# A change to a kernel

A Trainium2 kernel in raw Bass for eight cores. Each change is traced through the code before it is run; then its result is given, and at the end why.

## The inputs

From the reference program:

~~~python
kernel_name = 'mk_seq_postln_d1_jaxref_1024_720e92'
def setup_inputs(seed: int = 0):
    np.random.seed(seed)
    _w = jnp.asarray
    def _L0_attn_setup():
        import jax, jax.numpy as jnp
        import numpy as np
        EPS_LAM = 1e-08
        LN_EPS = 1e-05
        def _linear_recurrence(lam, values):
            B, T, D = values.shape
            a = jnp.broadcast_to(lam[None, None, :], (B, T, D))
            def combine(e1, e2):
                a1, b1 = e1
                a2, b2 = e2
                return (a1 * a2, a2 * b1 + b2)
            _, h = jax.lax.associative_scan(combine, (a, values), axis=1)
            return h
        key = jax.random.key(seed)
        ks = jax.random.split(key, 8)
        B, T, D = (8, 8192, 1024)
        x = jax.random.normal(ks[0], (B, T, D), dtype=jnp.float32)
        log_lambda_raw = jax.random.normal(ks[1], (D,), dtype=jnp.float32) * 0.5 - 1.0
        Wb = jax.random.normal(ks[2], (D, D), dtype=jnp.float32) / np.sqrt(D)
        bb = jnp.zeros((D,), dtype=jnp.float32)
        Wc = jax.random.normal(ks[3], (D, D), dtype=jnp.float32) / np.sqrt(D)
        bc = jnp.zeros((D,), dtype=jnp.float32)
        gamma = jnp.ones((D,), dtype=jnp.float32)
        beta = jnp.zeros((D,), dtype=jnp.float32)
        return {'x': x, 'log_lambda_raw': log_lambda_raw, 'Wb': Wb, 'bb': bb, 'Wc': Wc, 'bc': bc, 'gamma': gamma, 'beta': beta}
    _L0_attn_in = _L0_attn_setup()
    def _L0_ffn_setup():
        import jax, jax.numpy as jnp
        import numpy as np
        INT8_MAX = 127.0
        def _absmax_scale(x, axes):
            amax = jnp.max(jnp.abs(x), axis=axes, keepdims=True)
            return jnp.maximum(amax, 1e-12) / INT8_MAX
        key = jax.random.key(seed)
        k1, k2 = jax.random.split(key)
        lhs = jax.random.normal(k1, (4, 8192, 1024), dtype=jnp.float32)
        rhs = jax.random.normal(k2, (1024, 1024), dtype=jnp.float32)
        return {'lhs': lhs, 'rhs': rhs}
    _L0_ffn_in = _L0_ffn_setup()
    _d = {
        "L0_attn_x": _L0_attn_in["x"],
        "L0_attn_log_lambda_raw": _L0_attn_in["log_lambda_raw"],
        "L0_attn_Wb": _L0_attn_in["Wb"],
        "L0_attn_bb": _L0_attn_in["bb"],
        "L0_attn_Wc": _L0_attn_in["Wc"],
        "L0_attn_bc": _L0_attn_in["bc"],
        "L0_attn_gamma": _L0_attn_in["gamma"],
        "L0_attn_beta": _L0_attn_in["beta"],
        "L0_ffn_rhs": _L0_ffn_in["rhs"],
    }
    _x0 = _d["L0_attn_x"]
    _d["L0_attn_x"] = jax.random.normal(jax.random.fold_in(jax.random.key(seed), 1), (8, 8192, 1024), dtype=_x0.dtype)
    del _x0
    return _d
~~~

## The kernel

This version passes the check below.

~~~python
import contextlib
import numpy as np
import concourse.bass as bass
import concourse.mybir as mybir
from concourse.bass_utils import run_bass_kernel_spmd
F32 = mybir.dt.float32
BF16 = mybir.dt.bfloat16
AF = mybir.ActivationFunctionType
OP = mybir.AluOpType
AX = mybir.AxisListType
C23 = 12582912.0
C52 = 6755399441055744.0
LN_EPS = 1e-5
D = 1024
NDT = D // 128
CT = 256
def build_nc(T=8192):
    NT = T // 128
    NCH = T // CT
    NH = 2 * NCH
    nc = bass.Bass("TRN2", target_bir_lowering=False)
    xd = nc.dram_tensor("x", [T, D], F32, kind="ExternalInput")
    xTd = nc.dram_tensor("xT", [NH, 128, 4 * CT], F32, kind="ExternalInput")
    wbTd = nc.dram_tensor("wbT", [4, 128, NDT * 256], F32, kind="ExternalInput")
    wcTd = nc.dram_tensor("wcT", [D, D], F32, kind="ExternalInput")
    rhsTd = nc.dram_tensor("rhsT", [D, D], F32, kind="ExternalInput")
    lrd = nc.dram_tensor("lraw", [128, NDT], F32, kind="ExternalInput")
    bbd = nc.dram_tensor("bb", [128, NDT], F32, kind="ExternalInput")
    bcd = nc.dram_tensor("bc", [D], F32, kind="ExternalInput")
    gad = nc.dram_tensor("gamma", [D], F32, kind="ExternalInput")
    bed = nc.dram_tensor("beta", [D], F32, kind="ExternalInput")
    yd = nc.dram_tensor("y", [T, D], F32, kind="ExternalOutput")
    with contextlib.ExitStack() as stk:
        E = stk.enter_context
        def sbt(name, shape, dt=F32):
            return E(nc.sbuf_tensor(name, shape, dt))
        def sems(names):
            return [E(nc.semaphore(n)) for n in names.split()]
        wbh = sbt("wbh", [128, NDT * D], BF16)
        wbl = sbt("wbl", [128, NDT * D], BF16)
        wch = sbt("wch", [128, NDT * D], BF16)
        wcl = sbt("wcl", [128, NDT * D], BF16)
        qrs = sbt("qrs", [128, NDT * D], BF16)
        gam = sbt("gam", [128, D])
        bet = sbt("bet", [128, D])
        bcr = sbt("bcr", [128, D])
        csr = sbt("csr", [128, D])
        XT = [sbt(f"XT{i}", [128, 4 * CT]) for i in range(2)]
        xh = [sbt(f"xh{i}", [128, NDT * CT], BF16) for i in range(2)]
        xl = [sbt(f"xl{i}", [128, NDT * CT], BF16) for i in range(2)]
        gS = sbt("gS", [128, NDT * CT])
        hh = [sbt(f"hh{i}", [128, NDT * CT], BF16) for i in range(2)]
        hl = [sbt(f"hl{i}", [128, NDT * CT], BF16) for i in range(2)]
        pool = sbt("pool", [128, 11 * D])
        qb = [sbt(f"qb{i}", [128, D], BF16) for i in range(2)]
        qT = [sbt(f"qT{i}", [128, D], BF16) for i in range(2)]
        junk = sbt("junk", [128, D], BF16)
        idf = sbt("idf", [128, 128])
        idb = sbt("idb", [128, 128], BF16)
        small = sbt("small", [128, 64])
        stats = [sbt(f"stats{p}", [128, 32]) for p in range(4)]
        def pl(i, n=1):
            return pool[:, i * D:(i + n) * D]
        X = [pl(0), pl(1), pl(6), pl(7)]
        Z = [pl(2), pl(3), pl(8), pl(9)]
        Tb, Aq, Ab = pl(4), pl(5), pl(10)
        ST = [pl(2, 2), pl(4, 2), pl(6, 2), pl(8, 2)]
        RS = [pl(j) for j in (10, 4, 5, 6, 7, 8, 9, 10)]
        def col(o, w=1):
            return small[:, o:o + w]
        lamc, omc, bbc, nbb, csc, ics = (col(8 * j, 8) for j in range(6))
        wS, wN, cxc, i127, eps = (col(48 + j) for j in range(5))
        SCI = {nm: j for j, nm in enumerate(
            ("szn0", "szn1", "mu1", "be1", "sq1", "va1", "rs1", "sr1", "mu2", "be2", "sq2", "va2", "rs2",
             "nm2", "am", "sro", "ivs", "sr2", "mu3", "be3", "sq3", "va3", "rs3", "nm3"))}
        def sc(i, nm):
            o = SCI[nm]
            return stats[i % 4][:, o:o + 1]
        ps1 = [E(nc.psum_tensor(f"psa{i}", [128, 512], F32)) for i in range(3)]
        ps2 = [E(nc.psum_tensor(f"psb{i}", [128, 512], F32)) for i in range(2)]
        ps3 = [E(nc.psum_tensor(f"psc{i}", [128, 512], F32)) for i in range(2)]
        psq = E(nc.psum_tensor("psq", [128, D], BF16))
        ld_lam, ld_bb, ld_g, ld_be, ld_bc = sems("ld_lam ld_bb ld_g ld_be ld_bc")
        ld_wb = sems("ld_wb0 ld_wb1 ld_wb2 ld_wb3 ld_wb4")
        ld_wc = sems("ld_wc0 ld_wc1 ld_wc2 ld_wc3")
        ld_r = sems("ld_r0 ld_r1 ld_r2 ld_r3 ld_r4 ld_r5 ld_r6 ld_r7")
        ld_xT = sems("ld_xT0 ld_xT1")
        ld_x = sems("ld_x0 ld_x1 ld_x2 ld_x3")
        st_y = sems("st_y0 st_y1 st_y2 st_y3")
        g_iota, v_id, v_set, a_lam, v_om, a_wh, v_wl, a_ch, v_cl = sems(
            "g_iota v_id v_set a_lam v_om a_wh v_wl a_ch v_cl")
        v_bb, p_bc, v_bc = sems("v_bb p_bc v_bc")
        v_mx, v_cs, a_rA, g_rc, v_rr, p_rt, a_rt, p_cs, v_csr = sems("v_mx v_cs a_rA g_rc v_rr p_rt a_rt p_cs v_csr")
        a_xh, g_xl, p_m1, v_scan, a_hh, g_hl = sems("a_xh g_xl p_m1 v_scan a_hh g_hl")
        g_xc, g_xb, p_m2, v_z, v_s1, v_t, a_s1, v_r1 = sems("g_xc g_xb p_m2 v_z v_s1 v_t a_s1 v_r1")
        v_s2, a_s2, a_nm2, a_n2, v_am, a_A, v_q, p_tq, a_qT = sems("v_s2 a_s2 a_nm2 a_n2 v_am a_A v_q p_tq a_qT")
        p_m3, v_t3, v_r2, v_s3, a_s3, a_nm3, a_y = sems("p_m3 v_t3 v_r2 v_s3 a_s3 a_nm3 a_y")
        def quarter(w, n, k0=0, k1=NDT):
            return w[:].rearrange("p (k f) -> p k f", k=NDT)[:, k0:k1, n * 256:(n + 1) * 256]
        def stq(n, k0=0, k1=NDT):
            return ST[n].rearrange("p (k f) -> p k f", k=NDT)[:, k0:k1, :]
        def wrow(w, k):
            return w[:, k * D:(k + 1) * D]
        def strow(k):
            return ST[k // 2][:, (k % 2) * D:(k % 2 + 1) * D]
        with nc.Block() as blk:
            @blk.sync
            def _(e):
                def load_xT(m):
                    if m >= 2:
                        e.wait_ge(a_xh, m - 1)
                        e.wait_ge(g_xl, m - 1)
                    e.dma_start(XT[m % 2][:], xTd.ap()[m]).then_inc(ld_xT[m % 2], 16)
                def load_x(i):
                    if i >= 4:
                        e.wait_ge(v_r1, i - 3)
                    e.dma_start(X[i % 4], bass.AP(xd, i * 128 * D, [[D, 128], [1, D]])).then_inc(ld_x[i % 4], 16)
                def load_wc(n):
                    e.wait_ge(v_wl, n + 1)
                    e.dma_start(ST[n].rearrange("p (k f) -> p k f", k=2),
                                bass.AP(wcTd, n * 256 * D, [[D, 128], [128 * D, 2], [1, D]])).then_inc(ld_wc[n], 16)
                def load_r(j):
                    if j == 7:
                        e.wait_ge(v_rr, 1)
                    elif j:
                        e.wait_ge(v_cl, (4, 4, 6, 6, 8, 8)[j - 1])
                    e.dma_start(RS[j], bass.AP(rhsTd, j * 128 * D, [[D, 128], [1, D]])).then_inc(ld_r[j], 16)
                load_xT(0)
                e.dma_start(ST[0][:, 0:1024], wbTd.ap()[0, :, 0:1024]).then_inc(ld_wb[0], 16)
                e.dma_start(ST[0][:, 1024:2048], wbTd.ap()[0, :, 1024:2048]).then_inc(ld_wb[4], 16)
                load_xT(1)
                for n in range(1, 4):
                    e.dma_start(ST[n], wbTd.ap()[n]).then_inc(ld_wb[n], 16)
                load_xT(2)
                load_xT(3)
                for n in range(4):
                    load_wc(n)
                load_r(0)
                e.dma_start(bcr[:], bass.AP(bcd, 0, [[0, 128], [1, D]])).then_inc(ld_bc, 16)
                load_x(0)
                for j in range(1, 4):
                    load_r(j)
                e.dma_start(bet[:], bass.AP(bed, 0, [[0, 128], [1, D]])).then_inc(ld_be, 16)
                e.dma_start(gam[:], bass.AP(gad, 0, [[0, 128], [1, D]])).then_inc(ld_g, 16)
                load_x(1)
                load_xT(4)
                for j in range(4, 8):
                    load_r(j)
                load_xT(5)
                for i in range(2, 4):
                    e.wait_ge(v_rr, i + 2)
                    load_x(i)
                for s in range(NT + 3):
                    if s + 6 < NH:
                        load_xT(s + 6)
                    if 4 <= s + 2 < NT:
                        load_x(s + 2)
                    if 0 <= s - 2 < NT:
                        i = s - 2
                        e.wait_ge(a_y, i + 1)
                        e.dma_start(bass.AP(yd, i * 128 * D, [[D, 128], [1, D]]), Z[i % 4]).then_inc(st_y[i % 4], 16)
                for r in range(4):
                    e.wait_ge(st_y[r], 16 * (NT // 4))
            @blk.gpsimd
            def _(e):
                e.iota(idf[:], [[1, 128]], channel_multiplier=0,
                       allow_small_or_imprecise_dtypes=True).then_inc(g_iota, 1)
                e.iota(junk[:, 0:128], [[0, 128]], channel_multiplier=1,
                       allow_small_or_imprecise_dtypes=True).then_inc(g_iota, 1)
                def x_lo(m):
                    c, h = m // 2, m % 2
                    e.wait_ge(a_xh, m + 1)
                    if c >= 2:
                        e.wait_ge(p_m1, 4 * (c - 2) + 4)
                    e.tensor_tensor(xl[c & 1][:, h * 1024:(h + 1) * 1024], XT[m % 2][:],
                                    xh[c & 1][:, h * 1024:(h + 1) * 1024], OP.subtract).then_inc(g_xl, 1)
                def rhs_clip(j):
                    e.wait_ge(a_rA, j + 1)
                    e.tensor_scalar(RS[j], RS[j], cxc, 127.0, OP.subtract, OP.min).then_inc(g_rc, 1)
                def x_rows(i):
                    e.wait_ge(ld_x[i % 4], 16 * (i // 4 + 1))
                    if i < 2:
                        e.wait_ge(v_bc, 2)
                        e.wait_ge(v_cl, 2)
                    elif i < 4:
                        e.wait_ge(v_rr, i + 4)
                    if i >= 4:
                        e.wait_ge(st_y[i % 4], 16 * (i // 4))
                    e.tensor_tensor(Z[i % 4], X[i % 4], bcr[:], OP.add).then_inc(g_xc, 1)
                    e.wait_ge(g_xc, i + 1)
                    if i == 0:
                        e.wait_ge(ld_be, 16)
                    e.tensor_tensor(X[i % 4], X[i % 4], bet[:], OP.add).then_inc(g_xb, 1)
                def h_lo(m):
                    c, h = m // 2, m % 2
                    e.wait_ge(a_hh, m + 1)
                    if c >= 2:
                        e.wait_ge(p_m2, 4 * c - 4)
                    e.tensor_tensor(hl[c & 1][:, h * 1024:(h + 1) * 1024], gS[:, h * 1024:(h + 1) * 1024],
                                    hh[c & 1][:, h * 1024:(h + 1) * 1024], OP.subtract).then_inc(g_hl, 1)
                x_lo(0)
                x_lo(1)
                for s in range(-2, NT):
                    if s == 0:
                        rhs_clip(0)
                        rhs_clip(1)
                    if s == 1:
                        rhs_clip(4)
                    if s == 2:
                        rhs_clip(7)
                    if 0 <= s < NT:
                        x_rows(s)
                    if s == 0:
                        rhs_clip(2)
                    if s + 4 < NH:
                        x_lo(s + 4)
                    if s == 1:
                        rhs_clip(5)
                    if s + 2 < NH:
                        h_lo(s + 2)
                    if s == 0:
                        rhs_clip(3)
                    if s == 1:
                        rhs_clip(6)
            @blk.tensor
            def _(e):
                def mm1(c, g):
                    p, n = c & 1, 4 * c + g
                    b = n % 3
                    if g == 0:
                        e.wait_ge(a_xh, 2 * c + 1)
                    if n >= 3:
                        e.wait_ge(v_scan, 2 * (n - 3) + 2)
                    idx = 0
                    for t, (wt, xt) in enumerate(((wbh, xh), (wbl, xh), (wbh, xl))):
                        if t == 1 and c == 0:
                            e.wait_ge(v_wl, g + 1)
                        if t == 2 and g == 0:
                            e.wait_ge(g_xl, 2 * c + 2)
                        for kk in range(NDT):
                            if t == 0 and kk % 4 == 0 and c == 0:
                                e.wait_ge(a_wh, 1 + kk // 4 if g == 0 else g + 2)
                            if t == 0 and kk == 4 and g == 0:
                                e.wait_ge(a_xh, 2 * c + 2)
                            for jo in range(2):
                                j = 2 * g + jo
                                ins = e.matmul(ps1[b][:, jo * CT:(jo + 1) * CT],
                                               wt[:, kk * D + j * 128: kk * D + (j + 1) * 128],
                                               xt[p][:, kk * CT:(kk + 1) * CT],
                                               start=(idx == 0), stop=(idx == 47))
                                idx += 1
                    ins.then_inc(p_m1, 1)
                def bias_row():
                    e.wait_ge(v_bb, 2)
                    for h in range(2):
                        idx = 0
                        for t, (bt, wt) in enumerate(((qT[0], wch), (qT[1], wch), (qT[0], wcl))):
                            for kk in range(NDT):
                                if h == 0 and t == 0:
                                    e.wait_ge(a_ch, kk + 1)
                                if h == 0 and t == 2:
                                    e.wait_ge(v_cl, kk + 1)
                                ins = e.matmul(ps3[h][:], bt[:, kk * 128:(kk + 1) * 128],
                                               wt[:, kk * D + h * 512: kk * D + (h + 1) * 512],
                                               start=(idx == 0), stop=(idx == 23))
                                idx += 1
                        ins.then_inc(p_bc, 1)
                def rhs_T(j):
                    e.wait_ge(v_rr, j + 1)
                    if j:
                        e.wait_ge(a_rt, j)
                    else:
                        e.wait_ge(v_id, 2)
                    for kk in range(NDT):
                        ins = e.transpose(psq[:, kk * 128:(kk + 1) * 128],
                                          qT[j % 2][:, kk * 128:(kk + 1) * 128], idb[:])
                    ins.then_inc(p_rt, 1)
                def scale_row():
                    e.wait_ge(v_cs, 16)
                    e.wait_ge(v_bc, 2)
                    for j in range(NDT):
                        ins = e.transpose(ps3[j // 4][:, (j % 4) * 128:(j % 4 + 1) * 128],
                                          csc[:, j:j + 1].broadcast_to([128, 128]), idf[:])
                    ins.then_inc(p_cs, 1)
                def mm2(i, h):
                    c = i // 2
                    p, to = c & 1, (i % 2) * 128
                    if i:
                        e.wait_ge(v_z, 2 * (i - 1) + h + 1)
                    if h == 0:
                        e.wait_ge(a_hh, 2 * c + 2)
                    idx = 0
                    for t, (ht, wt) in enumerate(((hh, wch), (hh, wcl), (hl, wch))):
                        if t == 2 and h == 0:
                            e.wait_ge(g_hl, 2 * c + 2)
                        for kk in range(NDT):
                            ins = e.matmul(ps2[h][:], ht[p][:, kk * CT + to: kk * CT + to + 128],
                                           wt[:, kk * D + h * 512: kk * D + (h + 1) * 512],
                                           start=(idx == 0), stop=(idx == 23))
                            idx += 1
                    ins.then_inc(p_m2, 1)
                def tq(i):
                    if i == 0:
                        e.wait_ge(a_rt, 8)
                    else:
                        e.wait_ge(a_qT, i)
                    e.wait_ge(v_q, i + 1)
                    for kk in range(NDT):
                        ins = e.transpose(psq[:, kk * 128:(kk + 1) * 128],
                                          qb[i % 2][:, kk * 128:(kk + 1) * 128], idb[:])
                    ins.then_inc(p_tq, 1)
                def mm3(i, h):
                    if i == 0:
                        e.wait_ge(v_csr, h + 1)
                    else:
                        e.wait_ge(v_t3, 2 * (i - 1) + h + 1)
                    e.wait_ge(a_qT, i + 1)
                    for kk in range(NDT):
                        ins = e.matmul(ps3[h][:], qT[i % 2][:, kk * 128:(kk + 1) * 128],
                                       qrs[:, kk * D + h * 512: kk * D + (h + 1) * 512],
                                       start=(kk == 0), stop=(kk == NDT - 1))
                    ins.then_inc(p_m3, 1)
                for s in range(-2, NT - 2):
                    if s > 2:
                        tq(s - 2)
                    c, h = (s + 2) // 2, s % 2
                    mm1(c, 2 * h)
                    if s == 1:
                        rhs_T(2)
                    if s == 2:
                        rhs_T(6)
                    mm1(c, 2 * h + 1)
                    if s == 1:
                        rhs_T(3)
                    if s == 2:
                        rhs_T(7)
                        scale_row()
                        tq(0)
                    if 0 <= s - 2:
                        mm3(s - 2, 0)
                        mm3(s - 2, 1)
                    if s == 0:
                        bias_row()
                    if 0 <= s:
                        mm2(s, 0)
                        if s < 2:
                            rhs_T(4 * s)
                        mm2(s, 1)
                        if s < 2:
                            rhs_T(4 * s + 1)
                for i in range(NT - 2, NT):
                    mm2(i, 0)
                    mm2(i, 1)
                for i in range(NT - 4, NT):
                    tq(i)
                    mm3(i, 0)
                    mm3(i, 1)
            @blk.vector
            def _(e):
                def w_lo(n):
                    e.wait_ge(a_wh, n + 2)
                    e.tensor_tensor(quarter(wbl, n), stq(n), quarter(wbh, n), OP.subtract).then_inc(v_wl, 1)
                def wc_lo(k):
                    e.wait_ge(a_ch, k + 1)
                    e.scalar_tensor_tensor(wrow(wcl, k), strow(k), omc[:, k:k + 1], wrow(wch, k),
                                           OP.mult, OP.subtract).then_inc(v_cl, 1)
                def rhs_max(j):
                    e.wait_ge(ld_r[j], 16)
                    e.tensor_reduce(csc[:, j:j + 1], RS[j], AX.X, OP.max,
                                    apply_absolute_value=True).then_inc(v_mx, 1)
                    e.wait_ge(v_mx, j + 1)
                    e.tensor_scalar(csc[:, j:j + 1], csc[:, j:j + 1], 1e-12, i127, OP.max, OP.mult).then_inc(v_cs, 1)
                    e.wait_ge(v_cs, 2 * j + 1)
                    e.reciprocal(ics[:, j:j + 1], csc[:, j:j + 1]).then_inc(v_cs, 1)
                def rhs_round(j):
                    e.wait_ge(g_rc, j + 1)
                    if j < 2:
                        e.wait_ge(p_bc, 2)
                    else:
                        e.wait_ge(p_rt, j - 1)
                    e.tensor_scalar(qT[j % 2][:], RS[j], -127.0, None, OP.max).then_inc(v_rr, 1)
                def scan(n):
                    c, g = n // 4, n % 4
                    e.wait_ge(p_m1, n + 1)
                    if c:
                        e.wait_ge(a_hh, 2 * (c - 1) + g // 2 + 1)
                        e.wait_ge(g_hl, 2 * (c - 1) + g // 2 + 1)
                        e.wait_ge(v_scan, 2 * (n - 4) + 2)
                    for jo in range(2):
                        j = 2 * g + jo
                        init = gS[:, j * CT + CT - 1: j * CT + CT] if c else nbb[:, j:j + 1]
                        e.tensor_tensor_scan(gS[:, j * CT:(j + 1) * CT],
                                             lamc[:, j:j + 1].broadcast_to([128, CT]),
                                             ps1[n % 3][:, jo * CT:(jo + 1) * CT],
                                             init, OP.mult, OP.add).then_inc(v_scan, 1)
                def z_evac(i, h):
                    e.wait_ge(p_m2, 2 * i + h + 1)
                    e.wait_ge(g_xc, i + 1)
                    zh = Z[i % 4][:, h * 512:(h + 1) * 512]
                    e.scalar_tensor_tensor(zh, ps2[h][:], 1.0, zh, OP.mult, OP.add,
                                           accum_out=sc(i, f"szn{h}")).then_inc(v_z, 1)
                def mean_bias(mu, be, vsem, n):
                    e.wait_ge(vsem, n)
                    e.scalar_tensor_tensor(be, mu, mu, eps, OP.mult, OP.subtract, reverse1=True).then_inc(vsem, 1)
                def norm1_t(i):
                    if i == 0:
                        e.wait_ge(v_rr, 2)
                    e.wait_ge(v_z, 2 * i + 2)
                    e.tensor_scalar(sc(i, "mu1"), sc(i, "szn0"), sc(i, "szn1"), -1.0 / D,
                                    OP.add, OP.mult).then_inc(v_s1, 1)
                    mean_bias(sc(i, "mu1"), sc(i, "be1"), v_s1, 2 * i + 1)
                    if i == 0:
                        e.wait_ge(ld_g, 16)
                    e.scalar_tensor_tensor(Tb, Z[i % 4], sc(i, "mu1"), gam[:], OP.add, OP.mult).then_inc(v_t, 1)
                def norm1_r(i):
                    e.wait_ge(v_t, i + 1)
                    e.wait_ge(a_s1, 3 * i + 3)
                    e.wait_ge(g_xb, i + 1)
                    e.scalar_tensor_tensor(Z[i % 4], Tb, sc(i, "rs1"), X[i % 4], OP.mult, OP.add,
                                           accum_out=sc(i, "sr1")).then_inc(v_r1, 1)
                    e.wait_ge(v_r1, i + 1)
                    e.tensor_scalar(sc(i, "mu2"), sc(i, "sr1"), -1.0 / D, None, OP.mult).then_inc(v_s2, 1)
                    mean_bias(sc(i, "mu2"), sc(i, "be2"), v_s2, 2 * i + 1)
                def absmax(i):
                    e.wait_ge(a_n2, i + 1)
                    e.tensor_reduce(sc(i, "am"), Z[i % 4], AX.X, OP.max, apply_absolute_value=True).then_inc(v_am, 1)
                    e.wait_ge(v_am, 3 * i + 1)
                    e.tensor_scalar(sc(i, "sro"), sc(i, "am"), 1e-12, i127, OP.max, OP.mult).then_inc(v_am, 1)
                    e.wait_ge(v_am, 3 * i + 2)
                    e.reciprocal(sc(i, "ivs"), sc(i, "sro")).then_inc(v_am, 1)
                def q_round(i):
                    e.wait_ge(a_A, i + 1)
                    if i >= 2:
                        e.wait_ge(p_tq, i - 1)
                    e.tensor_scalar(qb[i % 2][:], Aq, cxc, None, OP.subtract).then_inc(v_q, 1)
                def mm3_evac(i):
                    for h in range(2):
                        e.wait_ge(p_m3, 2 * i + h + 1)
                        if h == 0:
                            e.wait_ge(v_am, 3 * i + 2)
                            e.wait_ge(v_csr, 2)
                            e.wait_ge(v_rr, 8)
                        e.scalar_tensor_tensor(Ab[:, h * 512:(h + 1) * 512], ps3[h][:], sc(i, "sro"),
                                               csr[:, h * 512:(h + 1) * 512], OP.mult, OP.mult).then_inc(v_t3, 1)
                    e.wait_ge(v_t3, 2 * i + 2)
                    e.wait_ge(a_A, i + 1)
                    e.scalar_tensor_tensor(Z[i % 4], Ab, 1.0, Z[i % 4], OP.mult, OP.add,
                                           accum_out=sc(i, "sr2")).then_inc(v_r2, 1)
                    e.wait_ge(v_r2, i + 1)
                    e.tensor_scalar(sc(i, "mu3"), sc(i, "sr2"), -1.0 / D, None, OP.mult).then_inc(v_s3, 1)
                    mean_bias(sc(i, "mu3"), sc(i, "be3"), v_s3, 2 * i + 1)
                e.memset(wS, 1.0).then_inc(v_set, 1)
                e.memset(i127, 127.0).then_inc(v_set, 1)
                e.memset(eps, LN_EPS).then_inc(v_set, 1)
                e.wait_ge(v_set, 3)
                e.reciprocal(i127, i127).then_inc(v_set, 1)
                e.tensor_scalar(wS, wS, C52, C52, OP.add, OP.subtract).then_inc(v_set, 1)
                e.wait_ge(v_set, 5)
                e.tensor_scalar(wN, wS, -1.0, 1.0, OP.mult, OP.add).then_inc(v_set, 1)
                e.tensor_scalar(cxc, wS, C52, C23, OP.mult, OP.bypass).then_inc(v_set, 1)
                e.wait_ge(v_set, 7)
                e.scalar_tensor_tensor(cxc, wN, C23, cxc, OP.mult, OP.add).then_inc(v_set, 1)
                e.wait_ge(g_iota, 2)
                e.tensor_tensor(idf[:], idf[:], junk[:, 0:128], OP.is_equal).then_inc(v_id, 1)
                e.wait_ge(v_id, 1)
                e.tensor_copy(idb[:], idf[:]).then_inc(v_id, 1)
                w_lo(0)
                e.wait_ge(a_lam, 1)
                e.tensor_scalar(omc, lamc, -1.0, 1.0, OP.mult, OP.add).then_inc(v_om, 1)
                w_lo(1)
                e.wait_ge(v_om, 1)
                e.tensor_scalar(ics, omc, 1e-30, None, OP.max).then_inc(v_om, 1)
                e.wait_ge(v_om, 2)
                e.reciprocal(ics, ics).then_inc(v_om, 1)
                e.wait_ge(v_om, 3)
                e.wait_ge(ld_bb, 16)
                e.tensor_tensor(bbc, bbc, ics, OP.mult).then_inc(v_om, 1)
                e.wait_ge(v_om, 4)
                e.tensor_scalar(nbb, bbc, -1.0, None, OP.mult).then_inc(v_om, 1)
                w_lo(2)
                e.wait_ge(v_om, 5)
                bbb = bbc.unsqueeze(2).broadcast_to([128, NDT, 128])
                e.tensor_copy(qT[0][:].rearrange("p (k f) -> p k f", k=NDT), bbb).then_inc(v_bb, 1)
                e.wait_ge(v_bb, 1)
                e.tensor_tensor(qT[1][:].rearrange("p (k f) -> p k f", k=NDT), bbb,
                                qT[0][:].rearrange("p (k f) -> p k f", k=NDT), OP.subtract).then_inc(v_bb, 1)
                scan(0)
                w_lo(3)
                for k in range(2):
                    scan(1 + k)
                    wc_lo(k)
                scan(3)
                for k in range(2, NDT):
                    wc_lo(k)
                for s in range(0, NT - 1):
                    i = s - 1
                    if s:
                        z_evac(i, 1)
                        norm1_t(i)
                        if s == 1:
                            rhs_round(2)
                        if s == 2:
                            rhs_round(6)
                        norm1_r(i)
                    if s + 2 < NT:
                        scan(2 * (s + 2))
                    if s == 0:
                        rhs_max(0)
                        rhs_max(1)
                    if s == 1:
                        rhs_max(5)
                    if s == 2:
                        rhs_round(7)
                    if s:
                        absmax(i)
                    if s == 1:
                        rhs_round(3)
                        rhs_max(6)
                    if s + 2 < NT:
                        scan(2 * (s + 2) + 1)
                    if s == 0:
                        rhs_max(2)
                        for h in range(2):
                            e.wait_ge(p_bc, h + 1)
                            if h == 0:
                                e.wait_ge(ld_bc, 16)
                            e.tensor_tensor(bcr[:, h * 512:(h + 1) * 512], ps3[h][:],
                                            bcr[:, h * 512:(h + 1) * 512], OP.add).then_inc(v_bc, 1)
                        rhs_round(0)
                        rhs_max(3)
                        rhs_round(1)
                        rhs_max(4)
                    if s == 2:
                        e.wait_ge(p_cs, 1)
                        for h in range(2):
                            e.tensor_copy(csr[:, h * 512:(h + 1) * 512], ps3[h][:]).then_inc(v_csr, 1)
                    if s:
                        q_round(i)
                    if s == 1:
                        rhs_round(4)
                        rhs_max(7)
                        rhs_round(5)
                    if 0 <= s - 2 < NT - 4:
                        mm3_evac(s - 2)
                    z_evac(s, 0)
                z_evac(NT - 2, 1)
                norm1_t(NT - 2)
                norm1_r(NT - 2)
                z_evac(NT - 1, 0)
                absmax(NT - 2)
                z_evac(NT - 1, 1)
                norm1_t(NT - 1)
                q_round(NT - 2)
                norm1_r(NT - 1)
                mm3_evac(NT - 4)
                absmax(NT - 1)
                q_round(NT - 1)
                mm3_evac(NT - 3)
                mm3_evac(NT - 2)
                mm3_evac(NT - 1)
            @blk.scalar
            def _(e):
                def x_hi(m):
                    c, h = m // 2, m % 2
                    e.wait_ge(ld_xT[m % 2], 16 * (m // 2 + 1))
                    if c >= 2:
                        e.wait_ge(p_m1, 4 * (c - 2) + 4)
                    e.copy(xh[c & 1][:, h * 1024:(h + 1) * 1024], XT[m % 2][:]).then_inc(a_xh, 1)
                def w_hi(n):
                    if n == 0:
                        for k0 in (0, 4):
                            e.wait_ge(ld_wb[k0], 16)
                            e.copy(quarter(wbh, 0, k0, k0 + 4), stq(0, k0, k0 + 4)).then_inc(a_wh, 1)
                    else:
                        e.wait_ge(ld_wb[n], 16)
                        e.copy(quarter(wbh, n), stq(n)).then_inc(a_wh, 1)
                def wc_hi(k):
                    e.wait_ge(ld_wc[k // 2], 16)
                    if k == 0:
                        e.wait_ge(v_om, 1)
                    e.activation(wrow(wch, k), strow(k), AF.Copy, scale=omc[:, k:k + 1]).then_inc(a_ch, 1)
                def rhs_A(j):
                    e.wait_ge(v_cs, 2 * j + 2)
                    e.activation(RS[j], RS[j], AF.Identity, bias=cxc, scale=ics[:, j:j + 1]).then_inc(a_rA, 1)
                def rhs_evac(j):
                    e.wait_ge(p_rt, j + 1)
                    e.copy(qrs[:].rearrange("p (k f) -> p k f", k=NDT)[:, :, j * 128:(j + 1) * 128],
                           psq[:].rearrange("p (k f) -> p k f", k=NDT)).then_inc(a_rt, 1)
                def h_hi(m):
                    c, h = m // 2, m % 2
                    e.wait_ge(v_scan, 4 * m + 4)
                    if c >= 2:
                        e.wait_ge(p_m2, 4 * c - 4)
                    e.copy(hh[c & 1][:, h * 1024:(h + 1) * 1024], gS[:, h * 1024:(h + 1) * 1024]).then_inc(a_hh, 1)
                def q_T(i):
                    e.wait_ge(p_tq, i + 1)
                    if i >= 2:
                        e.wait_ge(p_m3, 2 * (i - 2) + 2)
                    else:
                        e.wait_ge(p_rt, 7 + i)
                    e.copy(qT[i % 2][:], psq[:]).then_inc(a_qT, 1)
                def rstd(i, t, vsem, asem):
                    sq, be, va, rs = (sc(i, x + t) for x in ("sq", "be", "va", "rs"))
                    e.wait_ge(asem, 3 * i + 1)
                    e.wait_ge(vsem, 2 * i + 2)
                    e.activation(va, sq, AF.Ln, bias=be, scale=1.0 / D).then_inc(asem, 1)
                    e.wait_ge(asem, 3 * i + 2)
                    e.activation(rs, va, AF.Exp, bias=0.0, scale=-0.5).then_inc(asem, 1)
                def norm1(i):
                    e.wait_ge(v_z, 2 * i + 2)
                    e.activation(junk[:], Z[i % 4], AF.Square, accum_out=sc(i, "sq1")).then_inc(a_s1, 1)
                    rstd(i, "1", v_s1, a_s1)
                def norm2(i):
                    e.wait_ge(v_r1, i + 1)
                    e.activation(junk[:], Z[i % 4], AF.Square, accum_out=sc(i, "sq2")).then_inc(a_s2, 1)
                    rstd(i, "2", v_s2, a_s2)
                    e.wait_ge(a_s2, 3 * i + 3)
                    e.activation(sc(i, "nm2"), sc(i, "mu2"), AF.Copy, scale=sc(i, "rs2")).then_inc(a_nm2, 1)
                    e.wait_ge(a_nm2, i + 1)
                    e.activation(Z[i % 4], Z[i % 4], AF.Identity, bias=sc(i, "nm2"),
                                 scale=sc(i, "rs2")).then_inc(a_n2, 1)
                def scale_q(i):
                    e.wait_ge(a_n2, i + 1)
                    e.wait_ge(v_am, 3 * i + 3)
                    if i:
                        e.wait_ge(v_q, i)
                    else:
                        e.wait_ge(v_rr, 3)
                    e.activation(Aq, Z[i % 4], AF.Identity, bias=cxc, scale=sc(i, "ivs")).then_inc(a_A, 1)
                def norm3(i):
                    e.wait_ge(v_r2, i + 1)
                    e.activation(junk[:], Z[i % 4], AF.Square, accum_out=sc(i, "sq3")).then_inc(a_s3, 1)
                    rstd(i, "3", v_s3, a_s3)
                    e.wait_ge(a_s3, 3 * i + 3)
                    e.activation(sc(i, "nm3"), sc(i, "mu3"), AF.Copy, scale=sc(i, "rs3")).then_inc(a_nm3, 1)
                    e.wait_ge(a_nm3, i + 1)
                    e.activation(Z[i % 4], Z[i % 4], AF.Identity, bias=sc(i, "nm3"),
                                 scale=sc(i, "rs3")).then_inc(a_y, 1)
                e.dma_start(lamc, lrd.ap()).then_inc(ld_lam, 16)
                e.dma_start(bbc, bbd.ap()).then_inc(ld_bb, 16)
                e.wait_ge(ld_lam, 16)
                e.activation(lamc, lamc, AF.Sigmoid).then_inc(a_lam, 1)
                x_hi(0)
                w_hi(0)
                x_hi(1)
                w_hi(1)
                w_hi(2)
                x_hi(2)
                w_hi(3)
                x_hi(3)
                h_hi(0)
                for k in range(NDT):
                    wc_hi(k)
                    if k == 3:
                        h_hi(1)
                rhs_A(0)
                rhs_A(1)
                rhs_A(2)
                for s in range(0, NT - 1):
                    if s == 2:
                        rhs_evac(5)
                    if 2 < s < NT - 2:
                        q_T(s - 2)
                    i = s - 1
                    if s:
                        norm1(i)
                    if s == 1:
                        rhs_evac(2)
                    if s + 4 < NH:
                        x_hi(s + 4)
                    if s == 0:
                        rhs_A(3)
                        rhs_evac(0)
                        rhs_A(4)
                    if s == 1:
                        rhs_A(5)
                    if s == 2:
                        rhs_evac(6)
                    if s:
                        norm2(i)
                    if s == 1:
                        rhs_evac(3)
                    if s == 2:
                        rhs_evac(7)
                        q_T(0)
                    if s:
                        scale_q(i)
                    if s == 1:
                        rhs_A(6)
                    if s + 2 < NH:
                        h_hi(s + 2)
                    if s == 0:
                        rhs_evac(1)
                    if s == 1:
                        rhs_evac(4)
                        rhs_A(7)
                    if 0 <= s - 2 < NT - 4:
                        norm3(s - 2)
                norm1(NT - 2)
                norm2(NT - 2)
                q_T(NT - 4)
                scale_q(NT - 2)
                norm1(NT - 1)
                q_T(NT - 3)
                norm2(NT - 1)
                q_T(NT - 2)
                scale_q(NT - 1)
                norm3(NT - 4)
                q_T(NT - 1)
                norm3(NT - 3)
                norm3(NT - 2)
                norm3(NT - 1)
    return nc
def kernel(L0_attn_x, L0_attn_log_lambda_raw, L0_attn_Wb, L0_attn_bb,
           L0_attn_Wc, L0_attn_bc, L0_attn_gamma, L0_attn_beta, L0_ffn_rhs):
    B, T, _ = L0_attn_x.shape
    nc = build_nc(T=T)
    nc.finalize()
    def quarters(w):
        return np.ascontiguousarray(np.asarray(w).T.reshape(NDT, 128, 4, 256).transpose(2, 1, 0, 3)).reshape(4, 128, -1)
    def halves(x):
        x = x.reshape(T // CT, CT, 2, 4, 128).transpose(0, 2, 4, 3, 1)
        return np.ascontiguousarray(x).reshape(T // CT * 2, 128, 4 * CT)
    base = {
        "wbT": quarters(L0_attn_Wb),
        "wcT": np.ascontiguousarray(np.asarray(L0_attn_Wc).T),
        "rhsT": np.ascontiguousarray(np.asarray(L0_ffn_rhs).T),
        "lraw": np.ascontiguousarray(np.asarray(L0_attn_log_lambda_raw).reshape(NDT, 128).T),
        "bb": np.ascontiguousarray(np.asarray(L0_attn_bb).reshape(NDT, 128).T),
        "bc": np.ascontiguousarray(np.asarray(L0_attn_bc)),
        "gamma": np.ascontiguousarray(np.asarray(L0_attn_gamma)),
        "beta": np.ascontiguousarray(np.asarray(L0_attn_beta)),
    }
    x = np.asarray(L0_attn_x)
    in_maps = [dict(base, x=np.ascontiguousarray(x[b]), xT=halves(x[b]))
               for b in range(B)]
    res = run_bass_kernel_spmd(nc, in_maps, core_ids=list(range(B)))
    return np.stack([np.asarray(res.results[b]["y"]) for b in range(B)], axis=0)
~~~

## The check

Each version is built for the chip and then run in the instruction-level simulator with its race detector on. The run must end, and the outputs must be finite and agree with the reference within bounds. A version can fail by a data race, a semaphore race, a deadlock, NaN or inf, wrong values, a read of memory that it has not written, or a refusal by the build. The simulator fills memory that was never written with NaN and refuses most reads of bytes that still belong to an earlier tile. The race detector takes semaphore waits and drains, with what follows from them, as order. Queue order serves between TensorE's matmuls and transposes, except in the row-tile case below; on another engine it does not order a compute instruction's write after an earlier compute instruction's read, whatever the distance. It also counts as data races, when nothing orders them, two engines on one PSUM bank and 32-partition quadrant, reads included; two matmuls from different row tiles of one tiling mode into one bank and quadrant; and two Pool instructions in which different Q7 cores both read or both write the same 16 partitions, the cores being counted from each operand's start partition. A wait on an engine's compute instruction covers its earlier compute instructions. Most reads of SBUF or PSUM bytes last written under another tensor's name are refused, padding included.

## Change 1, to the kernel above

~~~diff
--- before.py
+++ after.py
@@ -93,7 +93,8 @@
         v_mx, v_cs, a_rA, g_rc, v_rr, p_rt, a_rt, p_cs, v_csr = sems("v_mx v_cs a_rA g_rc v_rr p_rt a_rt p_cs v_csr")
         a_xh, g_xl, p_m1, v_scan, a_hh, g_hl = sems("a_xh g_xl p_m1 v_scan a_hh g_hl")
         g_xc, g_xb, p_m2, v_z, v_s1, v_t, a_s1, v_r1 = sems("g_xc g_xb p_m2 v_z v_s1 v_t a_s1 v_r1")
-        v_s2, a_s2, a_nm2, a_n2, v_am, a_A, v_q, p_tq, a_qT = sems("v_s2 a_s2 a_nm2 a_n2 v_am a_A v_q p_tq a_qT")
+        v_s2, a_s2, a_nm2, a_n2, v_am, a_A, v_q = sems("v_s2 a_s2 a_nm2 a_n2 v_am a_A v_q")
+        ld_qT = sems("ld_qT0 ld_qT1")
         p_m3, v_t3, v_r2, v_s3, a_s3, a_nm3, a_y = sems("p_m3 v_t3 v_r2 v_s3 a_s3 a_nm3 a_y")
         def quarter(w, n, k0=0, k1=NDT):
             return w[:].rearrange("p (k f) -> p k f", k=NDT)[:, k0:k1, n * 256:(n + 1) * 256]
@@ -125,6 +126,14 @@
                     elif j:
                         e.wait_ge(v_cl, (4, 4, 6, 6, 8, 8)[j - 1])
                     e.dma_start(RS[j], bass.AP(rhsTd, j * 128 * D, [[D, 128], [1, D]])).then_inc(ld_r[j], 16)
+                def turn_q(i):
+                    if i >= 2:
+                        e.wait_ge(p_m3, 2 * (i - 2) + 2)
+                    else:
+                        e.wait_ge(p_rt, 7 + i)
+                    e.wait_ge(v_q, i + 1)
+                    e.dma_start_transpose(qT[i % 2][:].rearrange("p (k f) -> p k f", k=NDT),
+                                          qb[i % 2][:]).then_inc(ld_qT[i % 2], 16)
                 load_xT(0)
                 e.dma_start(ST[0][:, 0:1024], wbTd.ap()[0, :, 0:1024]).then_inc(ld_wb[0], 16)
                 e.dma_start(ST[0][:, 1024:2048], wbTd.ap()[0, :, 1024:2048]).then_inc(ld_wb[4], 16)
@@ -155,6 +164,12 @@
                         load_xT(s + 6)
                     if 4 <= s + 2 < NT:
                         load_x(s + 2)
+                    if 0 < s < NT - 2:
+                        turn_q(s - 1)
+                    if s == NT - 2:
+                        turn_q(NT - 3)
+                        turn_q(NT - 2)
+                        turn_q(NT - 1)
                     if 0 <= s - 2 < NT:
                         i = s - 2
                         e.wait_ge(a_y, i + 1)
@@ -299,30 +314,19 @@
                                            start=(idx == 0), stop=(idx == 23))
                             idx += 1
                     ins.then_inc(p_m2, 1)
-                def tq(i):
-                    if i == 0:
-                        e.wait_ge(a_rt, 8)
-                    else:
-                        e.wait_ge(a_qT, i)
-                    e.wait_ge(v_q, i + 1)
-                    for kk in range(NDT):
-                        ins = e.transpose(psq[:, kk * 128:(kk + 1) * 128],
-                                          qb[i % 2][:, kk * 128:(kk + 1) * 128], idb[:])
-                    ins.then_inc(p_tq, 1)
                 def mm3(i, h):
                     if i == 0:
                         e.wait_ge(v_csr, h + 1)
+                        e.wait_ge(a_rt, 8)
                     else:
                         e.wait_ge(v_t3, 2 * (i - 1) + h + 1)
-                    e.wait_ge(a_qT, i + 1)
+                    e.wait_ge(ld_qT[i % 2], 16 * (i // 2 + 1))
                     for kk in range(NDT):
                         ins = e.matmul(ps3[h][:], qT[i % 2][:, kk * 128:(kk + 1) * 128],
                                        qrs[:, kk * D + h * 512: kk * D + (h + 1) * 512],
                                        start=(kk == 0), stop=(kk == NDT - 1))
                     ins.then_inc(p_m3, 1)
                 for s in range(-2, NT - 2):
-                    if s > 2:
-                        tq(s - 2)
                     c, h = (s + 2) // 2, s % 2
                     mm1(c, 2 * h)
                     if s == 1:
@@ -335,7 +339,6 @@
                     if s == 2:
                         rhs_T(7)
                         scale_row()
-                        tq(0)
                     if 0 <= s - 2:
                         mm3(s - 2, 0)
                         mm3(s - 2, 1)
@@ -352,7 +355,6 @@
                     mm2(i, 0)
                     mm2(i, 1)
                 for i in range(NT - 4, NT):
-                    tq(i)
                     mm3(i, 0)
                     mm3(i, 1)
             @blk.vector
@@ -431,7 +433,7 @@
                 def q_round(i):
                     e.wait_ge(a_A, i + 1)
                     if i >= 2:
-                        e.wait_ge(p_tq, i - 1)
+                        e.wait_ge(ld_qT[i % 2], 16 * (i // 2))
                     e.tensor_scalar(qb[i % 2][:], Aq, cxc, None, OP.subtract).then_inc(v_q, 1)
                 def mm3_evac(i):
                     for h in range(2):
@@ -592,13 +594,6 @@
                     if c >= 2:
                         e.wait_ge(p_m2, 4 * c - 4)
                     e.copy(hh[c & 1][:, h * 1024:(h + 1) * 1024], gS[:, h * 1024:(h + 1) * 1024]).then_inc(a_hh, 1)
-                def q_T(i):
-                    e.wait_ge(p_tq, i + 1)
-                    if i >= 2:
-                        e.wait_ge(p_m3, 2 * (i - 2) + 2)
-                    else:
-                        e.wait_ge(p_rt, 7 + i)
-                    e.copy(qT[i % 2][:], psq[:]).then_inc(a_qT, 1)
                 def rstd(i, t, vsem, asem):
                     sq, be, va, rs = (sc(i, x + t) for x in ("sq", "be", "va", "rs"))
                     e.wait_ge(asem, 3 * i + 1)
@@ -659,8 +654,6 @@
                 for s in range(0, NT - 1):
                     if s == 2:
                         rhs_evac(5)
-                    if 2 < s < NT - 2:
-                        q_T(s - 2)
                     i = s - 1
                     if s:
                         norm1(i)
@@ -682,7 +675,6 @@
                         rhs_evac(3)
                     if s == 2:
                         rhs_evac(7)
-                        q_T(0)
                     if s:
                         scale_q(i)
                     if s == 1:
@@ -698,15 +690,11 @@
                         norm3(s - 2)
                 norm1(NT - 2)
                 norm2(NT - 2)
-                q_T(NT - 4)
                 scale_q(NT - 2)
                 norm1(NT - 1)
-                q_T(NT - 3)
                 norm2(NT - 1)
-                q_T(NT - 2)
                 scale_q(NT - 1)
                 norm3(NT - 4)
-                q_T(NT - 1)
                 norm3(NT - 3)
                 norm3(NT - 2)
                 norm3(NT - 1)
~~~

### Trace

1. The diff, in its order.
- Semaphores: `p_tq` and `a_qT` go; the pair `ld_qT` comes.
- SP: new `turn_q(i)`, a DMA transpose of `qb[i % 2]` into `qT[i % 2]`, viewed as [128, 8, 128].
- SP loop: `turn_q(s - 1)` for 0 < s < NT-2; the last three at s = NT-2, before that trip's store.
- TensorE: `tq` and its three call sites go; `mm3` takes `a_rt >= 8` at i = 0 and `ld_qT` instead of `a_qT`.
- VectorE: `q_round` waits on `ld_qT` instead of `p_tq`.
- ScalarE: `q_T` and its calls go. `psq` now serves only the rhs transposes.

2. Leftover names. `p_tq` was waited on in `q_T` and `q_round`; `a_qT` in `tq` and `mm3`. All four places are removed or rewritten, so no wait is left on a semaphore that nobody increments.

3. Is the transpose legal? It is issued from `blk.sync`, with bf16 source and destination, 128 partitions and an SBUF destination. The Trainium skill's DMA page requires HWDGE, a 2-byte dtype, a partition dimension that is a multiple of 16, and 32-byte alignment in SBUF. Tile rows of 2048 bytes and blocks of 256 bytes fit that, and `qb` and `qT` are whole tensors. The destination view steps partitions only in dim 0. The body of `dma_start_transpose` is not printed, so its acceptance of the three-dimensional destination stays a small uncertainty.

4. Do the values land as `mm3` needs? The removed code put block kk of `qb`, transposed, at `qT[:, kk*128:(kk+1)*128]`: qT[p, kk, f] = qb[f, kk*128+p]. The new call transposes [128, 1024] into [1024, 128], spread over [128, 8, 128]. With row kk*128+p at partition p, block kk, this matches. A different order of p and k would give wrong values; the printed lines do not show the builder's convention, but 128-row blocks are what the view's shape suggests.

5. Two transposes in flight. The same page warns that transposes from two descriptor streams silently corrupt each other. Every `turn_q` is on SP and no other queue transposes, so one stream exists. No remote writes are present either.

6. `qT` overwrites. For i = 0 the wait is `p_rt >= 7`. `rhs_T(6)` is the last reader of `qT[0]`, and its increment is the seventh. For i = 1, `p_rt >= 8` covers `rhs_T(7)` on `qT[1]`. The vector writers `rhs_round(6)` and `rhs_round(7)` come before those through `v_rr`. For i = 10, `p_m3 >= 18` covers both halves of `mm3(8)`. For i = 63, `p_m3 >= 124` covers `mm3(61)`. The overwrites are ordered.

7. `qb`. `turn_q(i)` waits `v_q >= i + 1` before reading. `q_round(2)` waits `ld_qT[0] >= 16`, transpose 0's full completion; `q_round(63)` waits `ld_qT[1] >= 496`, the 31st odd transpose, i = 61. The full count means that the transfer has finished, so the source is free.

8. Can a wait on `ld_qT` be met by mixed increments? Transpose i+2 is issued only after `v_q >= i + 3`, hence after `q_round(i+2)` passed its wait for transpose i, and after `p_m3 >= 2*i + 2`, hence after `mm3(i)` passed its two waits. At most one transpose per parity is outstanding, and no wait is overtaken by a later increment. The parity split also keeps neighbours 0 and 1 off each other's count.

9. `qrs` and `psq`. `tq(0)` formerly carried `a_rt >= 8`, which ordered `qrs` for `mm3`. The new line `e.wait_ge(a_rt, 8)` in `mm3(0, h)` replaces it, and later `mm3` calls follow on the same TensorE queue. `psq` ends with `rhs_evac(7)`; no later writer exists. `ps3` keeps `v_csr` at i = 0 and `v_t3` afterwards.

10. Orders that vanished with `q_T` and `tq`. Did something else lean on them? `x_hi` waits `p_m1` itself, `h_hi` waits `p_m2`, and `scale_q` waits `v_q >= i` before rewriting `Aq`. `mm1` waits `v_scan`; `mm2` waits `v_z`. For stats slots, mu3 and be3 of row i-4 are read by `norm3(i-4)`; their rewriting follows `x_rows(i)`, which waits `st_y` for store i-4, which waits `a_y`. `z_evac(i)` passes this on by `g_xc >= i + 1`. sro and ivs are covered by `v_t3` and `a_A`. Nothing printed relied solely on the removed waits.

11. Startup deadlock? SP trip 1 blocks in `turn_q(0)` until `p_rt >= 7`, which `rhs_T(6)` gives in TensorE trip 2. That needs `mm1(2, 0)` with xT halves 4 and 5, loaded in the preamble, and `rhs_round(6)` in vector trip 2, after `norm1_t(1)`. Rows 1 to 3 were loaded before the SP loop. `x_hi(6)` and `x_hi(7)` use halves issued at SP trips 0 and 1, before the transposing wait. `rhs_T(6)` also needs `a_rt >= 6`, which is `rhs_evac(5)` at the start of ScalarE trip 2. So `turn_q(0)` is released. `mm3(0, 0)` follows `scale_row` and waits `v_csr >= 1`, copied in vector trip 2 ahead of `q_round(1)`. No cycle.

12. A middle trip, s = 20. SP does `load_xT(26)` (needs `x_hi(24)` and `x_lo(24)`, trip 20), `load_x(22)` (`v_r1 >= 19`), `turn_q(19)` (`v_q >= 20`, vector trip 20; `p_m3 >= 36`, `mm3(17)` in TensorE trip 19), then store 18. Does `q_round(19)` need any later SP work? Its row was loaded at SP trip 17; `x_rows(20)`, ahead of `x_lo(24)`, needs store 16, SP trip 18. The scans of trip 20 use halves up to 23, loaded earlier. `mm3(18)` uses transpose 18 from SP trip 19. `q_round(19)` stands before `mm3_evac(18)` in the vector code, so store 18 behind the transpose does no harm.

13. The tail, NT = 64. At SP trip 62: `turn_q(61)`, `turn_q(62)`, `turn_q(63)`, then store 60. `q_round(62)` needs transpose 60, SP trip 61. `turn_q(62)` needs `mm3(60)`, which needs `v_t3` of 59, done in the vector loop. `turn_q(63)` needs `mm3(61)`, which needs `mm3_evac(60)`, placed before `q_round(63)`; and `q_round(63)` needs transpose 61, issued first. `x_rows(63)` needs store 59, SP trip 61. Store 60 gates none of these, so the tail drains. Transposes number 64, 32 per parity, and the last `mm3` waits 512.

14. Weighing. No race, semaphore mix or cycle was found. The riskiest new access is the DMA write of `qT[i % 2]`, closed by the `p_m3` and `p_rt` waits in `turn_q`, with `mm3` closed by `ld_qT`. What remains is the unseen builder's treatment of the three-dimensional destination. The forecast is a pass.

Verdict before the run: it passes the check (chance of passing: 80 in 100).

### Result

The version passed the check. It also gave the right result on a Trainium2 chip.

## Why change 1 passed

A near version failed with a data race:

~~~text
RaceCondition: Single-core race (core 0)
READ(qrs) without proper synchronization with prior op WRITE(qrs) which is Activation instruction #60, but this READ is only synchronized with Activation instructions through #59.
Prior Instruction I-16283 : ACT TensorCopy out=[dt.bfloat16@qrs_set+896:[[8192, 128], [1024, 8], [1, 128]]] in=[dt.bfloat16@psq_set:[[1024, 128], [1, 1024]]]  update:S[a_rt]++1
Current Instruction I-2213 :  PE Matmult out=[dt.float32@psc1_set:[[512, 128], [1, 512]]] in=[dt.bfloat16@qrs_set+512:[[8192, 128], [1, 512]], dt.bfloat16@qT0_set:[[1024, 128], [1, 128]]] start_tensor_calc=True stop_tensor_calc=False tile_size=(128, 128) tile_position=(0, 0) 
~~~

From that version to this one:

~~~diff
--- before.py
+++ after.py
@@ -318,4 +318,5 @@
                     if i == 0:
                         e.wait_ge(v_csr, h + 1)
+                        e.wait_ge(a_rt, 8)
                     else:
                         e.wait_ge(v_t3, 2 * (i - 1) + h + 1)
~~~

The read most easily left unordered was that of `qrs`, not that of the rerouted `qT`. In the first kernel `tq(0)` held `e.wait_ge(a_rt, 8)`, and `mm3` followed it on TensorE. Deleting `tq` removes that wait. The old wait `a_qT >= 1` in `mm3(0, h)` covered the same write, because `q_T(0)` came after `rhs_evac(7)` on ScalarE; it goes too.

The new `ld_qT` wait does not order `qrs` as either of them did. `turn_q(0)` waits for `p_rt >= 7` and `v_q >= 1`; neither follows from `rhs_evac(7)`. On `a_rt`, `rhs_T(7)` waits only for 7, which reaches `rhs_evac(6)`. `v_csr` leads back to `a_n2 >= 2`, the end of `norm2(1)`, issued just before `rhs_evac(7)`; that fits the message's #59 against #60.

The near version, without the line, failed there. The writer at `qrs_set+896` with `update:S[a_rt]++1` is `rhs_evac(7)`, columns 896 to 1023. The reader at `qrs_set+512` into `psc1` is `mm3(0, 1)`, first block. `mm3(0, 0)` reads columns 0 to 511 of each block and misses that write.

`e.wait_ge(a_rt, 8)` in `mm3` at i = 0 orders both halves and all later calls on TensorE. The rule, a cross-engine read needs a wait covering the last write, comes from the check's text and the message.

The trace in hindsight. The forecast was right. Step 9 decided it: `a_rt >= 8` moved from `tq(0)` into `mm3`. It did not show why no other wait implies it.

Step 10 is too wide: "Nothing printed relied solely on the removed waits". The `mm3(0, 1)` read of columns 896 to 1023 relied solely on two removed waits, `a_rt >= 8` in `tq(0)` and `a_qT >= 1` in `mm3`; without them and without the new line the near run races, and the new line, which step 9 names, makes up for both.

The other counts hold on recount: 18, 124, 496, 36 and 512. Steps 3 and 4 rested on a guess about `dma_start_transpose`, whose body is not printed; the simulator and chip results settle that it accepts the three-dimensional view and that the block order is right.

To carry over. When a TensorE transpose and its evacuation are replaced by a DMA transpose, list every wait in the deleted block, and check which other buffers, such as a weight tile written by ScalarE, it was ordering for later matmuls.
